# A change to a kernel

A Trainium2 kernel in raw Bass. Each change is traced through the code before it is run; then its result is given, and at the end why.

## The inputs

The reference program's inputs, by name, type and shape:

~~~text
x: float32 [3125, 256]
src: int32 [50000]
dst: int32 [50000]
L0_gnn_weight: float32 [256, 256]
L0_gnn_bias: float32 [256]
L1_gnn_W_conv: float32 [256, 128]
L1_gnn_b_conv: float32 [128]
L1_gnn_W_lin: float32 [128, 64]
L1_gnn_b_lin: float32 [64]
L1_gnn_W_dec1: float32 [64, 128]
L1_gnn_b_dec1: float32 [128]
L1_gnn_W_dec2: float32 [128, 256]
L1_gnn_b_dec2: float32 [256]
L2_gnn_W1: float32 [256, 256]
L2_gnn_b1: float32 [256]
L2_gnn_W2: float32 [256, 256]
L2_gnn_b2: float32 [256]
L2_gnn_a: float32 [1]
L3_gnn_W_gc: float32 [256, 256]
L3_gnn_b_gc: float32 [256]
L3_gnn_W_res: float32 [256, 256]
L3_gnn_b_res: float32 [256]
L3_gnn_Wg: float32 [256, 64]
L3_gnn_bg: float32 [64]
L3_gnn_w1: float32 [64, 256, 512]
L3_gnn_b1: float32 [64, 512]
L3_gnn_w2: float32 [64, 512, 256]
L3_gnn_b2: float32 [64, 256]
L3_gnn_gamma: float32 [256]
L3_gnn_beta: float32 [256]
~~~

## The kernel

This version passes the check below. Parts that the changes do not touch are left out, as marked.

~~~python
from contextlib import ExitStack
import concourse.bass as bass
from concourse import mybir
ALU = mybir.AluOpType
ACT = mybir.ActivationFunctionType
AX = mybir.AxisListType
F32 = mybir.dt.float32
F32R = mybir.dt.float32r
BF16 = mybir.dt.bfloat16
F16 = mybir.dt.float16
I32 = mybir.dt.int32
U32 = mybir.dt.uint32
U8 = mybir.dt.uint8
P = 128
TOP = 2
CAP = 1024
# ... lines 17 to 30 stand in the diff
        self.eng.wait_ge(self.sem, self.base + self.n)
def gnn_program(nc, A, out):
    x, src, dst = A["x"], A["src"], A["dst"]
    N, F = x.shape
    E = src.shape[0]
    T = (N + P - 1) // P
    NP = T * P
# ... lines 38 to 42 left out
    NE, _, H = A["L3_gnn_w1"].shape
    HT = H // P
    KF = F // P
    PARTS = 2
    BANK = 512
# ... lines 48 to 55 left out
    SPLIT = 5
    CUT = (T + 1) // 2 * P
    ROUND = 3
    TURNED = P + 2
    ROUNDS = -(-T // ROUND)
    MAXCH = TOP * N // P + NE
# ... lines 62 to 68 stand in the diff
    a_rev = nc.dram_tensor("counts_dst_on_rows", (T, P, T * P), F32, kind="Internal").ap()
# ... lines 70 to 76 stand in the diff
        sems = {}
        def S(name):
            if name not in sems:
                sems[name] = ctx.enter_context(nc.semaphore(name))
            return sems[name]
        X = sb("X", [P, T, F])
        blk = [sb(f"blk{n}", [P, T * P], F32R) for n in range(2)]
        rblk = sb("rblk", [P, T * P], F32R)
        identF = sb("identF", [P, P])
        identR = sb("identR", [P, TURNED], F32R)
        zrow = sb("zrow", [P, BANK], BF16)
        ones = sb("ones", [P, P])
# ... lines 89 to 100 left out
        bc = {k: sb("bc_" + k, [P, F]) for k in ("l0", "dec2", "h1", "h2", "gc", "res", "gam", "bet")}
# ... lines 102 to 113 left out
        order = sb("order", [32, 33], I32)
        heavy = sb("heavy", [1, 1], I32)
        totals = sb("totals", [P, 2])
        G = sb("G", [P, F])
# ... lines 118 to 134 left out
        vmask = sb("vmask", [P, P])
        iota_e = sb("iota_e", [P, NE])
        valid = sb("valid", [P, T])
        trash = sb("trash", [P, TOP, T])
        pcol = sb("pcol", [P, 1])
        etab = sb("etab", [1, P], I32)
# ... lines 141 to 147 stand in the diff
            return (v if dt == BF16 else v.bitcast(dt)), at + n * w
        region = ExitStack()
        def rg(name, shape, dt=F32):
            return region.enter_context(nc.sbuf_tensor(name, shape, dt))
# ... lines 152 to 158 left out
        at = 0
        iota_f, at = view(xsb, at, FW, F16)
        iota_p, at = view(xsb, at, P, F16)
        src_rows_i, at = view(xsb, at, EG * P, I32)
        dst_rows_i, at = view(xsb, at, EG * P, I32)
        src_rows, at = view(xsb, at, EG * P, F32)
        dst_rows, at = view(xsb, at, EG * P, F32)
        chunk_lo, at = view(xsb, at, EG * 32, F32)
        chunk_hi, at = view(xsb, at, EG * 32, F32)
        chunk_id, at = view(xsb, at, EG * P, F32)
        in_band, at = view(xsb, at, EG * P, F32)
        scr1, at = view(xsb, at, EG * P, F32)
        bandcol, at = view(xsb, at, 8, F32)
        bandrow, at = view(xsb, at, 5 * 32, F32)
        dcol, at = view(xsb, at, EG * P, F32)
        scol, at = view(xsb, at, EG * P, F32)
        fcol, at = view(xsb, at, EG * P, F32)
        srccol, at = view(xsb, at, EG * P, F32)
        icol, at = view(xsb, at, EG * P, I32)
        v, at = view(xsb, at, 2 * EG * P, F16)
        pairs_d = v.rearrange("p (c two) -> p c two", two=2)
        nodes, at = view(xsb, at, NP, F16)
# ... lines 181 to 186 left out
        one_s, at = view(xsa, 0, UNROLL * one_w, BF16)
        one_s = one_s.rearrange("p (b s) -> p b s", b=UNROLL)
        one_d, at = view(xsa, at, UNROLL * P, BF16)
# ... lines 190 to 196 left out
        X4 = rg("X4", [P, T, F])
        mx = rg("route", [P, 10240], BF16)
        over = ExitStack()
        region.close()
        mw = over.enter_context(nc.sbuf_tensor("expert_weights", [P, T * PARTS * F * 2], BF16))
        over.close()
        def cut(buf, at, shape, dt=F32):
            n = 1
            for s_ in shape:
                n *= s_
            v, at = view(buf, at, n, dt)
            if len(shape) == 2:
                v = v.rearrange("p (a b) -> p a b", a=shape[0])
            return v, at
        at = 0
        top_val, at = cut(mx, at, (T, 8))
        top_idx, at = cut(mx, at, (2 * TOP,))
        gap, at = cut(mx, at, (T,))
        keep, at = cut(mx, at, (TOP, T))
        slot, at = cut(mx, at, (TOP, T))
        above, at = cut(mx, at, (TOP,))
# ... lines 218 to 221 left out
        rooms, at = cut(mx, at, (2, NE))
        ends_at, at = cut(mx, at, (NE,))
        pages, at = cut(mx, at, (1,))
        new, at = cut(mx, at, (NE,))
        new_end, at = cut(mx, at, (NE,))
        of_page, at = cut(mx, at, (NE,))
        moved, at = cut(mx, at, (NE,))
        grown, at = cut(mx, at, (NE,))
        page_rows, at = cut(mx, at, (1,))
        taken, at = cut(mx, at, (NE,))
        so_far, at = cut(mx, at, (NE,))
        further, at = cut(mx, at, (NE,))
        past_room, at = cut(mx, at, (2, NE))
        rows_of, at = cut(mx, at, (NE,))
        picked, at = cut(mx, at, (TOP, NE))
        page_expert, at = cut(mx, at, (NE,))
        page_end, at = cut(mx, at, (1,))
        beyond, at = cut(mx, at, (1,))
# ... lines 240 to 246 stand in the diff
            at = 0
            for bufs, shape, n in lot:
                for _ in range(n):
# ... lines 250 to 265 stand in the diff
        pD, pD2 = [psum[:, 4, 0:F], psum[:, 5, 0:F]], [psum[:, 6, 0:F], psum[:, 7, 0:F]]
        plin, pdec, px4 = psum[0:HL, 5, 0:P], psum[:, 5, P:2 * P], psum[:, 5, 0:F]
        block = ctx.enter_context(nc.Block())
        PHASES = ["load", "table", "l0", "l1", "h1a", "h1b", "h2a", "h2b", "l3", "route", "experts",
# ... lines 270 to 313 left out
        def carry_wait(e):
            e.sem_inc(S("waits_carried"), 1)
        def nothing(i, par):
            pass
        def tiles(e, body):
            pipeline(e, [(0, body)])
        def pipeline(e, stages, whole=None, unrolled=False):
# ... lines 321 to 338 left out
        def sync_moe(e):
            def expert_of(c):
                return e.value_load(etab[0:1, bass.ds(c, 1)], min_val=0, max_val=NE - 1)
            def load_rows(c, n):
                e.dma_start(xin[n], xbuf[bass.ds(c * P, P), :]).then_inc(S(f"rows_in{n}"), 16)
# ... lines 344 to 353 left out
            for c in range(RING):
                load_w1(c, c)
                load_w2(c, c)
            phase_end(e, "l3")
            e.wait_ge(S("rows_zeroed"), 2 * 16 * (T - 3))
# ... lines 359 to 364 stand in the diff
            turns = e.value_load(nturn[0:1, 0:1], min_val=1, max_val=MAXCH // RING)
            with e.Fori(0, turns) as j:
                for n in range(RING):
                    c = RING * j + n
                    ex = expert_of(c + RING)
# ... lines 370 to 376 left out
            for n in range(RING):
                for name in ("rows_in", "w1_in", "w2_in", "b2_in"):
# ... lines 379 to 384 stand in the diff
                e.wait_ge(S("out_made"), (g + 1) * SPLIT)
                lo, hi = g * SPLIT, min((g + 1) * SPLIT, T - 1)
                e.dma_start(out[lo * P:hi * P, :].rearrange("(t p) f -> p t f", p=P), X4[:, lo:hi, :])\
                    .then_inc(S("out_stored"), 16)
                stores += 1
            e.dma_start(out[(T - 1) * P:N, :], X4[0:LAST, T - 1, :]).then_inc(S("out_stored"), 16)
            e.wait_ge(S("out_stored"), 16 * stores + 16)
        def pe_moe(e):
            for h in range(HT):
                mm = e.transpose(psum[:, 5, h * NE:(h + 1) * NE], b1rows[:, h * P:(h + 1) * P], identF[0:NE, 0:NE])
            mm.then_inc(S("b1_turned"), 1)
            e.wait_ge(S("chunk_experts"), 1)
            e.transpose(psum[0:1, 6, 0:P], ecol[:, 0:1], identF[:, :]).then_inc(S("chunk_experts_up"), 1)
            phase_end(e, "route")
            def turn(c, j, n, par):
                e.wait_ge(S(f"rows_in{n}"), 16 * j + 16)
                for k in range(KF):
                    mm = e.transpose(psum[:, par, k * P:(k + 1) * P], xin[n][:, k * P:(k + 1) * P], identF[:, :])
                mm.then_inc(S("chunk_turned"), 1)
            def hidden(c, j, n, par):
                e.wait_ge(S("chunk_copied"), c + 1)
                e.wait_ge(S(f"w1_in{n}"), 16 * j + 16)
                for h in range(HT):
                    for k in range(KF):
                        mm = e.matmul(psum[:, 2 + par, h * P:(h + 1) * P], w1s[n][:, k, h * P:(h + 1) * P],
                                      xTs[par][:, k * P:(k + 1) * P], start=(k == 0), stop=(k == KF - 1))
                mm.then_inc(S("hidden_summed"), 1)
            def rows_out(c, j, n, par):
# ... lines 413 to 415 left out
                for h in range(HT):
                    mm = e.matmul(psum[:, 4 + par, 0:F], hTs[par][:, h, :], w2s[n][:, h, :],
# ... lines 418 to 423 stand in the diff
            with e.Fori(0, turns) as j:
                for n in range(RING):
                    c = RING * j + n
                    par = n % 2
                    e.wait_ge(S("chunk_copied"), c + 1)
                    turn(c + 2, j + (n + 2) // RING, (n + 2) % RING, par)
                    e.wait_ge(S("gelu_made"), c)
# ... lines 431 to 446 stand in the diff
        def act_moe(e):
            e.wait_ge(S("top_gap"), 1)
            e.activation(gate[:, 1, :], gap, ACT.Exp).then_inc(S("top_exp"), 1)
            e.wait_ge(S("b1_turned"), 1)
            e.activation(b1T[:, :, :].rearrange("p h x -> p (h x)"), psum[:, 5, 0:HT * NE], ACT.Copy)\
# ... lines 452 to 454 left out
            def gelu(c, par):
                ex = e.value_load(etab[0:1, bass.ds(c, 1)], min_val=0, max_val=NE - 1)
                e.wait_ge(S("hidden_summed"), c + 1)
                for h in range(HT):
                    mm = e.activation(hTs[par][:, h, :], psum[:, 2 + par, h * P:(h + 1) * P], ACT.Gelu,
                                      bias=b1T[:, h, bass.ds(ex, 1)])
                mm.then_inc(S("gelu_made"), 1)
            turns = e.value_load(nturn[0:1, 0:1], min_val=1, max_val=MAXCH // RING)
            gelu(0, 0)
            with e.Fori(0, turns) as j:
                for n in range(RING):
                    c, par = RING * j + n, n % 2
# ... lines 467 to 482 stand in the diff
            st.done(e.tensor_scalar(eint[0:1, 0:1], pages[0:1, 0:1], float(RING - 1), None, ALU.add))
            st.done(e.tensor_scalar(nturn[0:1, 0:1], eint[0:1, 0:1], RING.bit_length() - 1, None,
                                    ALU.arith_shift_right))
            e.wait_ge(S("chunk_experts_up"), 1)
            st.done(e.tensor_copy(etab[0:1, :], psum[0:1, 6, 0:P]))
# ... lines 488 to 494 stand in the diff
            st.done(e.tensor_tensor(gate[:, 1, :], gate[:, 1, :], gate[:, 0, :], ALU.mult))
# ... lines 496 to 504 stand in the diff
            turns = e.value_load(nturn[0:1, 0:1], min_val=1, max_val=MAXCH // RING)
            with e.Fori(0, turns) as j:
                for n in range(RING):
                    c, par = RING * j + n, n % 2
# ... lines 509 to 511 left out
                    e.wait_ge(S(f"b2_in{n}"), 16 * j + 16)
                    e.wait_ge(S(f"rows_stored{n}"), 16 * j)
# ... lines 514 to 537 stand in the diff
            V3, G3 = [m[:, :].rearrange("p (k c) -> p k c", k=KF) for m in (V, G2)]
            st.done(e.tensor_scalar(V[:, :], psum[:, 1, 0:F], 1.0 / N, EPS, ALU.mult, ALU.add))
            st.done(e.tensor_tensor(V3, V3, diagonal, ALU.mult))
            e.tensor_reduce(bn_r[:, 0:KF], V3, AX.X, ALU.add).then_inc(S("bn_var"), 1)
            e.wait_ge(S("bn_rstd"), 1)
            e.tensor_tensor(G3, diagonal, bn_r[:, 0:KF].unsqueeze(2).to_broadcast(halves), ALU.mult)\
                .then_inc(S("bn_diagonal"), 1)
# ... lines 545 to 589 stand in the diff
            for g in range(T // SPLIT):
# ... lines 591 to 598 stand in the diff
            n = [0]
            def load(o, i):
                e.dma_start(o, i).then_inc(ld, 16)
# ... lines 602 to 610 left out
            e.wait_ge(ld, n[0])
# ... lines 612 to 629 left out
            load(col["a"][:, :], A["L2_gnn_a"].rearrange("(p a) -> p a", a=1).to_broadcast([P, 1]))
            def zero_rows(buf, c, n):
                e.dma_start(buf[bass.ds(c * P, n * P), :].rearrange("(p k) f -> p k f", p=P),
                            zrow[:, :].bitcast(F32).unsqueeze(1).to_broadcast([P, n, F]))\
# ... lines 634 to 640 stand in the diff
                    e.dma_start(blk[0][:, lo:hi].bitcast(F32), a_fwd[0:1, :, lo:hi].rearrange("a p c -> p (a c)"))\
# ... lines 642 to 682 left out
            def blocks(ph, mat, mat2, after=None):
# ... lines 684 to 697 left out
                if ph == "l0":
                    load_block(ph, mat, 1, 1)
                for i in range(2):
                    load_rest(ph, mat2, i)
# ... lines 702 to 708 stand in the diff
                load_rest(ph, mat2, T - 1)
# ... lines 710 to 719 left out
        def _(e):
# ... lines 721 to 723 left out
            for g in range(EG):
                e.transpose(psum[:, 0, g * P:(g + 1) * P], src_rows[:, g * P:(g + 1) * P], identF[:, :])
                mm = e.transpose(psum[:, 1, g * P:(g + 1) * P], dst_rows[:, g * P:(g + 1) * P], identF[:, :])
            mm.then_inc(S("edges_turned"), 1)
            e.wait_ge(S("chunk_ends"), 2)
            for g in range(EG):
                e.matmul(psum[0:32, 2, g * P:(g + 1) * P], chunk_lo[:, g * 32:(g + 1) * 32], identF[:, :],
                         start=True, stop=True)
                mm = e.matmul(psum[0:32, 3, g * P:(g + 1) * P], chunk_hi[:, g * 32:(g + 1) * 32], identF[:, :],
                              start=True, stop=True)
            mm.then_inc(S("chunk_rows"), 1)
            e.wait_ge(S("band_cols_ready"), 2)
            for k in range(2):
                mm = e.transpose(psum[0:1, 4, k * 32:(k + 1) * 32], bandcol[0:32, k:k + 1], identF[0:32, 0:32])
            mm.then_inc(S("band_rows_up"), 1)
            phase_end(e, "table")
            def chunks(b, par, ends, side):
                _, before, middle, upto = ends
# ... lines 742 to 745 left out
                def groups(lo, hi, by):
                    with e.Fori(lo, hi, by) as k:
                        for n in range(by):
# ... lines 749 to 752 left out
                            e.matmul(o, one_d[:, u, :], one_s[:, u, 0:FW + 1], start=False, stop=True,
                                     skip_group_check=True).then_inc(S("onehots_used"), 1)
                            e.matmul(psum[:, par, 0:BANK], zrow[:, 0:P], zrow[:, 0:BANK], start=False, stop=True,
                                     skip_group_check=True)
# ... lines 757 to 761 left out
            def turn_rounds(lo, hi):
                def do(b, par):
# ... lines 764 to 766 left out
                    for r in range(lo, hi):
                        e.wait_ge(S("band_turned"), TURNS * b + r)
                        s, tiles_ = turned_tiles(par, r)
                        for k, t in enumerate(tiles_):
                            o = k % 3 * TURNED
                            mm = e.matmul(psum[:, s + k // 3, o:o + TURNED], band_rows[par][:, t * P:(t + 1) * P],
                                          identR[:, :], start=True, stop=True)
                        mm.then_inc(S("band_transposed"), 1)
# ... lines 775 to 791 left out
            e.matmul(psum[:, 0, 0:2], ones[:, :], totals[:, :], start=True, stop=True).then_inc(S("edges_summed"), 1)
            e.wait_ge(S("heavy_known"), 1)
            is_heavy = e.value_load(heavy[0:1, 0:1], min_val=0, max_val=1)
            with e.If(is_heavy > 0):
                heavy_join(e, 1)
                with e.Fori(0, T) as b:
                    _, before, _, upto = groups_of(e, b)
# ... lines 799 to 803 left out
                    with e.Fori(before, upto) as k:
                        e.wait_ge(S("wide_ready"), (FIELDS + 1) * (k + 1))
                        for q in range(NB):
                            w = min(BANK, FIELDS * FW - q * BANK)
                            mm = e.matmul(psum[:, q, 0:w], one_d[:, 0, :], wide_s[:, q * BANK:q * BANK + w],
                                          start=False, stop=True, skip_group_check=True)
                        mm.then_inc(S("wide_used"), 1)
# ... lines 811 to 813 left out
                    for n in range(2):
                        for r in range(ROUNDS):
                            e.wait_ge(S("rest_turned"), 2 * ROUNDS * b + ROUNDS * n + r)
                            for t in range(r * ROUND, min(T, (r + 1) * ROUND)):
                                v = band_rows[n][:, t * P:(t + 1) * P]
                                e.matmul(psum[:, 7, 2 * t:2 * t + 2], v, identR[:, P:TURNED], start=False, stop=True,
                                         skip_group_check=True)
                                o = (t - r * ROUND) * TURNED
                                mm = e.matmul(psum[:, 0, o:o + TURNED], v, identR[:, :], start=True, stop=True)
                            mm.then_inc(S("rest_transposed"), 1)
                heavy_join(e, 2)
                heavy_join(e, 3)
            def aggregate(ph, XS, Fw, own, steps):
                def add(i, par, side):
# ... lines 828 to 835 left out
                    for k in range(T):
# ... lines 837 to 840 left out
                        mm = e.matmul(o, blk[n][:, k * P:(k + 1) * P], XS[:, k, :, 0:Fw],
                                      start=(k == 0), stop=(k == T - 1 and not own))
                        if (k + 1) * P == CUT:
                            mm.then_inc(S("half_used"), 1)
                        if k == 0:
                            with e.If(is_heavy > 0):
                                e.wait_ge(S("rest_in"), 16 * past(ph, "summed") + 16 * i + 16)
                                carry_wait(e)
# ... lines 849 to 857 left out
                    if own:
                        mm = e.matmul(o, identR[:, 0:P],
# ... lines 860 to 870 left out
            def turn(ph, need, sig, o, a, nt):
                def step(i, par):
                    e.wait_ge(S("tile_" + need), past(ph, need) + i + 1)
                    v = a[par] if isinstance(a, list) else a
                    for k in range(nt):
                        mm = e.transpose(o[:, k * P:(k + 1) * P], v[:, k * P:(k + 1) * P], identF[:, :])
# ... lines 877 to 1043 left out
        def _(e):
# ... lines 1045 to 1119 left out
            groups = words[0][0:1, 0:32]
# ... lines 1121 to 1169 left out
            def cut(b, par):
                e.wait_ge(S("words_read"), b + 1)
                if not (isinstance(b, int) and b < 1):
                    e.wait_ge(S("lower_cast"), 2 * b)
                    e.wait_ge(S("upper_cast"), b)
                for m, mask in enumerate(MASKS):
                    e.tensor_scalar(digits[:, m, :], words[par][:, 0:FW], mask, 3 * m, ALU.bitwise_and,
                                    ALU.logical_shift_right).then_inc(S("digits_cut"), 1)
# ... lines 1178 to 1207 left out
            with e.If(is_heavy > 0):
                heavy_join(e, 1)
                with e.Fori(0, T) as b:
                    chunk_loop(e.value_load(order[0:1, bass.ds(b, 1)], min_val=0, max_val=T - 1), wide, groups_of(e, b), 1, 3, UNROLL)
                    e.wait_ge(S("plane0_made"), b + 1)
                    e.tensor_tensor(band_rows[1][:, :], psum[:, :, :].rearrange("p b c -> p (b c)")[:, 0:NP],
                                    band_rows[0][:, :].bitcast(F32), ALU.subtract).then_inc(S("plane1_made"), 1)
# ... lines 1215 to 1226 left out
            def split_v(ph, a, XS, w, i):
                e.wait_ge(S("tile_part0"), past(ph, "part0") + i + 1)
                e.tensor_tensor(XS[:, bass.ds(i, 1), 1, 0:w].rearrange("p a f -> p (a f)"), a,
                                XS[:, bass.ds(i, 1), 0, 0:w].rearrange("p a f -> p (a f)").bitcast(F32),
                                ALU.subtract).then_inc(S("tile_part1"), 1)
# ... lines 1232 to 1236 left out
            def moments(ph, st, i, a):
                st.done(e.bn_stats(st6[:, :], a))
                carry_wait(e)
# ... lines 1240 to 1253 left out
            for t in range(T):
                if t % SPLIT == 0:
                    e.wait_ge(S("norms_ready"), t // SPLIT + 1)
                e.wait_ge(S("tile_part0"), t + 1)
                e.scalar_tensor_tensor(XSa[:, t, 1, :], X[:, t, :], nsrc[:, t:t + 1], XSa[:, t, 0, :].bitcast(F32),
                                       ALU.mult, ALU.subtract).then_inc(S("tile_part1"), 1)
            e.wait_ge(S("norms_ready"), T // SPLIT + 2)
# ... lines 1261 to 1267 stand in the diff
                st0.tile(i)
                e.wait_ge(S("tile_pre"), past("l0", "pre") + i + 1)
                st0.done(e.tensor_tensor(V[:, :], pD[par], bc["l0"][:, :], ALU.add))
                e.tensor_scalar(U[:, :], V[:, :], 0.0, None, ALU.min).then_inc(S("tile_negative"), 1)
                st0.done(e.scalar_tensor_tensor(R2[:, :], V[:, :], 0.0, row(X, i), ALU.max, ALU.add))
                e.wait_ge(S("tile_exped"), past("l0", "exped") + i + 1)
                st0.done(e.scalar_tensor_tensor(V[:, :], G2[:, :], -1.0, R2[:, :], ALU.add, ALU.add))
                layernorm("l0", st0, i, V[:, :], Xn[par])
            def l0_split(i, par):
                e.wait_ge(S("tile_proj"), past("l0", "proj") + i + 1)
                e.wait_ge(S("tile_part1"), past("l0", "part1") + i)
                e.tensor_scalar(V2[:, 0:HC], pD2[par][:, 0:HC], tcol(dis, i), None, ALU.mult)\
                    .then_inc(S("tile_scaled"), 1)
# ... lines 1281 to 1287 stand in the diff
                st1.tile(i)
                e.wait_ge(S("tile_pre"), past("l1", "pre") + i + 1)
                st1.done(e.tensor_tensor(V[:, :], pD[0], bc["dec2"][:, :], ALU.add))
                st1.done(e.tensor_tensor(V[:, :], V[:, :], row(X, i), ALU.add))
# ... lines 1292 to 1295 left out
            def hyperedge(ph):
                def body(i, par):
                    e.wait_ge(S("tile_part1"), past(ph, "part1") + i)
                    read_sum(ph, i, par, F, binv)
# ... lines 1300 to 1306 stand in the diff
                st2.done(e.tensor_tensor(V[:, :], V[:, :], bc["h1"][:, :], ALU.add))
                prelu(st2, G[:, :], V[:, :], U[:, :]).then_inc(S("tile_active"), 1)
            def h1b_split(i, par):
# ... lines 1310 to 1316 stand in the diff
                read_sum("h2b", i, par, F, dinv)
                st3.done(e.tensor_tensor(made[par], G[:, :], bc["h2"][:, :], ALU.add))
                st3.done(e.tensor_tensor(made[par], made[par], row(X, i), ALU.add))
# ... lines 1320 to 1323 left out
            def h2b_active(i, par):
                st3.done(prelu(st3, made[par], made[par], U[:, :]))
                st3.done(e.tensor_tensor(made[par], made[par], row(X, i), ALU.add))
                moments("h2b", st3, i, made[par])
            def h2b_split(i, par):
                e.wait_ge(S("tile_scaled"), past("h2b", "scaled") + i + 1)
# ... lines 1330 to 1336 stand in the diff
            e.memset(page_rows, float(P))
            st.done(e.tensor_scalar(ends_at, iota_e[:, :], float(P), float(P), ALU.mult, ALU.add))
# ... lines 1339 to 1345 left out
            def l3_x4(i, par):
                e.wait_ge(S("tile_pre"), past("l3", "pre") + i + 1)
                e.wait_ge(S("tile_x4_kept"), past("l3", "x4_kept") + i)
                e.tensor_tensor(V[:, :], pD[0], bc["gc"][:, :], ALU.add).then_inc(S("tile_x4_made"), 1)
            def l3_top(i, par):
                st4.tile(i)
# ... lines 1352 to 1356 left out
                carry_wait(e)
                st4.done(e.max(top_val[:, i, :], U[:, 0:NE]))
                carry_wait(e)
# ... lines 1360 to 1363 left out
                if i == T - 1:
                    e.tensor_scalar(picks[par], picks[par], valid[:, T - 1:T], None, ALU.mult).then_inc(S("picks_valid"), 1)
# ... lines 1366 to 1369 left out
            def l3_slots(i, par):
# ... lines 1371 to 1378 left out
                e.tensor_tensor(rows_of, rank, room, ALU.subtract).then_inc(S("ranks_read"), 1)
# ... lines 1380 to 1390 left out
                if i == T - 1:
                    e.tensor_scalar(slot[:, :, i], slot[:, :, i], beyond, None, ALU.add).then_inc(S("picks_valid"), 1)
                    e.wait_ge(S("picks_valid"), 2)
                st5.done(e.scalar_tensor_tensor(above, slot[:, :, i], 0.0, trash[:, :, i], ALU.is_lt, ALU.mult))
                e.tensor_tensor(slot_to[:, :, i], slot[:, :, i], above, ALU.max).then_inc(S("slots_ready"), 1)
# ... lines 1396 to 1402 stand in the diff
            e.wait_ge(S("pool_cleared"), 1)
            e.affine_select(out=identF[:, :], in_=identF[:, :], compare_op=ALU.not_equal, fill=1.0, base=0,
                            pattern=[[-1, P]], channel_multiplier=1).then_inc(S("ident_set"), 1)
            e.iota(iota_f, [[1, FW]], base=0, channel_multiplier=0, allow_small_or_imprecise_dtypes=True)\
# ... lines 1407 to 1416 left out
            for m in (triB, vmask):
                e.memset(m[:, :], 1.0).then_inc(S("masks_set"), 1)
            e.memset(valid[:, :], 1.0).then_inc(S("masks_set"), 1)
            e.wait_ge(S("masks_set"), 3)
            e.affine_select(out=triB[:, :], in_=triB[:, :], compare_op=ALU.is_gt, fill=0.0, base=0,
                            pattern=[[1, P]], channel_multiplier=-1).then_inc(S("masks_set"), 1)
            e.affine_select(out=vmask[:, :], in_=vmask[:, :], compare_op=ALU.is_ge, fill=0.0, base=LAST - 1,
                            pattern=[[0, P]], channel_multiplier=-1).then_inc(S("masks_set"), 1)
            e.affine_select(out=valid[:, :], in_=valid[:, :], compare_op=ALU.is_ge, fill=0.0, base=N - 1,
                            pattern=[[-P, T]], channel_multiplier=-1).then_inc(S("masks_set"), 1)
            e.iota(iota_e[:, :], [[1, NE]], base=0, channel_multiplier=0, allow_small_or_imprecise_dtypes=True)\
# ... lines 1428 to 1437 stand in the diff
            e.sem_inc(S("band_turned"), 1)
            def cast(b, par):
                e.wait_ge(S("words_read"), b + 1)
                carry_wait(e)
                e.tensor_copy(indeg[:, bass.ds(band_of(b, par), 1)], words[par][:, FW:FW + 1]).then_inc(S("degree_kept"), 1)
# ... lines 1443 to 1445 left out
                carry_wait(e)
                for m in range(2):
                    e.wait_ge(S("digits_cut"), len(MASKS) * b + m + 1)
                    carry_wait(e)
# ... lines 1450 to 1467 left out
            e.wait_ge(S("norms_ready"), T // SPLIT + 2)
            def norm_tile(ph, lag):
                def body(i, par):
                    e.wait_ge(S("tile_moments"), past(ph, "moments") + i + 1)
                    carry_wait(e)
# ... lines 1473 to 1481 left out
            norm_tile("l0", 2)
# ... lines 1483 to 1491 left out
            def l3_scatter(i, par):
                e.wait_ge(S("slots_ready"), i + 1)
                e.wait_ge(S("tile_x4_kept"), past("l3", "x4_kept") + i + 1)
# ... lines 1495 to 1500 stand in the diff
                e.tensor_tensor(moved, new, further, ALU.mult).then_inc(done, 1)
                e.tensor_tensor(rooms, rooms, taken.unsqueeze(1).to_broadcast([P, TOP, NE]), ALU.subtract).then_inc(done, 1)
                e.tensor_tensor(grown, new, page_rows.to_broadcast([P, NE]), ALU.mult).then_inc(done, 1)
# ... lines 1504 to 1531 left out
~~~

## The check

Each version is built for the chip and then run in the instruction-level simulator with its race detector on. The run must end, and the outputs must be finite and agree with the reference within bounds. A version can fail by a data race, a semaphore race, a deadlock, NaN or inf, wrong values, a read of memory that it has not written, or a refusal by the build. The simulator fills memory that was never written with NaN and refuses most reads of bytes that still belong to an earlier tile.

## Change 1, to the kernel above

~~~diff
--- before.py
+++ after.py
@@ -17,14 +17,15 @@
 EPS = 1e-05
 FAR = 8191
 FALL = 65536.0
+LOADS = 32
 PAGE_STEPS = 7
 RING = 4
 class Steps:
-    def __init__(self, eng, sem, per_tile=0):
-        self.eng, self.sem, self.per_tile, self.base, self.n = eng, sem, per_tile, 0, 0
+    def __init__(self, eng, sem, per_tile=0, past=0):
+        self.eng, self.sem, self.per_tile, self.past, self.base, self.n = eng, sem, per_tile, past, past, 0
     def tile(self, i):
         assert self.n in (0, self.per_tile), (self.n, self.per_tile)
-        self.base, self.n = i * self.per_tile, 0
+        self.base, self.n = self.past + i * self.per_tile, 0
     def done(self, ins):
         self.n += 1
         ins.then_inc(self.sem, 1)
@@ -62,7 +63,7 @@
     MAXCH = -(-MAXCH // RING) * RING
     ZROWS = -(-(MAXCH + RING) // (T - 3))
     NCH = MAXCH + RING
-    YCH = ZROWS * (T - 3)
+    YROWS = -(-(1 + TOP * NP) // (P * (T - 3)))
     TRASH = NCH * P
     assert FIELDS * FW >= N and FW == 4 * 87 and FW + 1 < BANK and T % 2 == 1 and T % SPLIT == 0 and NCH <= P and F == 256 and HC == P
     a_fwd = nc.dram_tensor("counts_src_on_rows", (T, P, T * P), F32, kind="Internal").ap()
@@ -70,7 +71,8 @@
     a_fwd2 = nc.dram_tensor("rests_src_on_rows", (T, P, T * P), F32, kind="Internal").ap()
     a_rev2 = nc.dram_tensor("rests_dst_on_rows", (T, P, T * P), F32, kind="Internal").ap()
     xbuf = nc.dram_tensor("expert_rows_in", (TRASH + TOP * NP, F), F32, kind="Internal").ap()
-    ybuf = nc.dram_tensor("expert_rows_out", (YCH * P, F), F32, kind="Internal").ap()
+    ybuf = nc.dram_tensor("expert_rows_out", (YROWS * (T - 3) * P, F), F32, kind="Internal").ap()
+    ids = nc.dram_tensor("pick_of_row", (TRASH + TOP * NP, 1), F32, kind="Internal").ap()
     with ExitStack() as ctx:
         def sb(name, shape, dt=F32):
             return ctx.enter_context(nc.sbuf_tensor(name, shape, dt))
@@ -141,7 +143,10 @@
         nturn = sb("nturn", [1, 1], I32)
         gate = sb("gate", [P, TOP, T])
         slot_to = sb("slot_to", [P, TOP, T], U32)
-        slot_from = sb("slot_from", [P, TOP, T], U32)
+        pick_id = sb("pick_id", [P, TOP, T])
+        pick_rows = sb("pick_rows", [P, P])
+        pick_of = sb("pick_of", [P, P], U32)
+        pick_col = [sb(f"pick_col{n}", [P, 1], U32) for n in range(RING)]
         def view(buf, at, n, dt):
             w = 2 if dt in (F32, I32, U32) else 1
             v = buf[:, at:at + n * w]
@@ -240,7 +245,7 @@
         ecol, at = cut(mx, at, (2,))
         eint, at = cut(mx, at, (2,), I32)
         assert at <= 10240
-        w1s, w2s, xin, xTs, hTs, yout, b2s, ring = ([] for _ in range(8))
+        w1s, w2s, xin, xTs, hTs, yout, b2s = ([] for _ in range(7))
         for base, lot, room in ((mw, ((w1s, (KF, H), RING), (w2s, (HT, F), RING)), T * PARTS * F * 2),
                                 (mx, ((xin, (F,), RING), (yout, (F,), RING), (b2s, (F,), RING), (xTs, (F,), 2),
                                       (hTs, (HT, P), 2)), 10240)):
@@ -250,16 +255,16 @@
                     v, at = cut(base, at, shape)
                     bufs.append(v)
             assert at <= room
-        for n in range(4):
-            v, _ = cut(mw, 2 * n * TOP * F, (TOP, F))
-            ring.append(v)
-        at = 8 * TOP * F
-        SQ, at = cut(mw, at, (T, F))
-        out_stats, at = cut(mw, at, (T, 6))
-        out_mv, at = cut(mw, at, (T, 2))
-        out_r, at = cut(mw, at, (T,))
-        bn_r, at = cut(mw, at, (KF,))
-        assert at <= T * PARTS * F * 2
+        picked_rows = mw[:, :].bitcast(F32).rearrange("p (t k f) -> p t k f", t=T, k=TOP)
+        at = 0
+        sums_of, at = cut(mx, at, (T // SPLIT, F))
+        squares_of, at = cut(mx, at, (T // SPLIT, F))
+        out_stats, at = cut(mx, at, (T, 6))
+        out_mv, at = cut(mx, at, (T, 2))
+        out_r, at = cut(mx, at, (T,))
+        out_shift, at = cut(mx, at, (T,))
+        bn_r, at = cut(mx, at, (KF,))
+        assert at <= 10240
         psum = ctx.enter_context(nc.psum_tensor("psum", [P, 8, BANK], F32))
         agg = [psum[:, 0, :], psum[:, 1, :]]
         pT, pT2 = psum[:, 2, 0:F], psum[:, 3, 0:F]
@@ -359,6 +364,7 @@
             carry_wait(e)
             e.wait_ge(S("experts_known"), 1)
             phase_end(e, "route")
+            e.dma_start(pick_rows[0:NCH, :], ids[0:NCH * P, :].rearrange("(c p) a -> c (p a)", p=P)).then_inc(S("inputs_loaded"), 16)
             for c in range(RING):
                 load_rows(c, c)
                 load_b2(c, c)
@@ -379,6 +385,13 @@
                     e.wait_ge(S(f"{name}{n}"), 16 * turns + 16)
             carry_wait(e)
             phase_end(e, "experts")
+            for g in range(T // SPLIT):
+                lo, hi = g * SPLIT, (g + 1) * SPLIT
+                e.dma_start(picked_rows[:, lo:hi, :, :].rearrange("p t k f -> p t (k f)"),
+                            ybuf[1 + TOP * lo * P:1 + TOP * hi * P, :].rearrange("(t p k) f -> p t (k f)", t=SPLIT, p=P))\
+                    .then_inc(S(f"outs_in{g}"), 16)
+            for g in range(T // SPLIT):
+                e.wait_ge(S(f"outs_in{g}"), 16)
             phase_end(e, "combine")
             stores = 0
             for g in range(T // SPLIT):
@@ -418,6 +431,8 @@
                                   start=(h == 0), stop=(h == HT - 1))
                 mm.then_inc(S("chunk_summed"), 1)
             turns = e.value_load(nturn[0:1, 0:1], min_val=1, max_val=MAXCH // RING)
+            e.wait_ge(S("inputs_loaded"), 16 * (LOADS + 2))
+            e.transpose(psum[:, 6, 0:P], pick_rows[:, :], identF[:, :]).then_inc(S("ids_turned"), 1)
             turn(0, 0, 0, 0)
             turn(1, 0, 1, 1)
             hidden(0, 0, 0, 0)
@@ -431,16 +446,11 @@
                     hidden(c + 1, j + (n + 1) // RING, (n + 1) % RING, 1 - par)
                     rows_out(c, j, n, par)
             phase_end(e, "experts")
-            for n in range(2):
-                e.matmul(psum[:, n, 0:F], zrow[:, 0:P], zrow[:, 0:F], start=True, stop=True)
-            for n, (name, buf) in enumerate((("combined", X4), ("squared", SQ))):
-                with e.Fori(0, T - 1) as t:
-                    e.wait_ge(S(name), t + 1)
-                    r = buf[:, bass.ds(t, 1), :].rearrange("p a f -> p (a f)")
-                    e.matmul(psum[:, n, 0:F], ones[:, :], r, start=False, stop=True, skip_group_check=True)
-                e.wait_ge(S(name), T)
-                e.matmul(psum[:, n, 0:F], vmask[:, :], buf[:, T - 1, :], start=False, stop=True,
-                         skip_group_check=True).then_inc(S("bn_summed"), 1)
+            for n, (name, buf) in enumerate((("combined", sums_of), ("squares_added", squares_of))):
+                for g in range(T // SPLIT):
+                    e.wait_ge(S(name), g + 1)
+                    mm = e.matmul(psum[:, n, 0:F], ones[:, :], buf[:, g, :], start=(g == 0), stop=(g == T // SPLIT - 1))
+                mm.then_inc(S("bn_summed"), 1)
             e.wait_ge(S("bn_diagonal"), 1)
             e.matmul(psum[:, 2, 0:F], ones[:, :], G2[:, :], start=True, stop=True).then_inc(S("bn_spread"), 1)
             phase_end(e, "combine")
@@ -467,16 +477,28 @@
                     e.wait_ge(S("chunk_summed"), c)
                     gelu(c + 1, 1 - par)
             phase_end(e, "experts")
-            def square(t, par):
-                e.wait_ge(S("centred"), t + 1)
-                e.activation(SQ[:, bass.ds(t, 1), :].rearrange("p a f -> p (a f)"),
-                             X4[:, bass.ds(t, 1), :].rearrange("p a f -> p (a f)"), ACT.Square)\
-                    .then_inc(S("squared"), 1)
-            tiles(e, square)
+            for t in range(T):
+                if t % SPLIT == 0:
+                    e.wait_ge(S(f"outs_in{t // SPLIT}"), 16)
+                for k in range(TOP):
+                    v = picked_rows[:, t, k, :]
+                    e.activation(v, v, ACT.Copy, scale=gate[:, k, t:t + 1]).then_inc(S("picks_scaled"), 1)
+            for g in range(T // SPLIT):
+                lo, hi = g * SPLIT, (g + 1) * SPLIT
+                e.wait_ge(S("centred"), g + 1)
+                if hi == T:
+                    hi -= 1
+                    e.activation(picked_rows[:, hi, 1, :], X4[:, hi, :], ACT.Square, scale=valid[:, hi:hi + 1])\
+                        .then_inc(S("squared"), 1)
+                e.activation(picked_rows[:, lo:hi, 1, :], X4[:, lo:hi, :], ACT.Square).then_inc(S("squared"), 1)
             phase_end(e, "combine")
-        def dve_moe(e):
+            for g in range(T // SPLIT):
+                e.wait_ge(S("out_shift"), g + 1)
+                for t in range(g * SPLIT, (g + 1) * SPLIT):
+                    e.activation(X4[:, t, :], X4[:, t, :], ACT.Identity, scale=out_r[:, t:t + 1], bias=out_shift[:, t:t + 1])\
+                        .then_inc(S("out_made"), 1)
+        def dve_moe(e, st):
             phase_end(e, "l3")
-            st = Steps(e, S("dve_route"))
             e.wait_ge(S("page_steps"), PAGE_STEPS * T)
             st.done(e.tensor_tensor(page_expert, page_expert, iota_e[:, :], ALU.mult))
             e.tensor_reduce(ecol[:, 0:1], page_expert, AX.X, ALU.add).then_inc(S("chunk_experts"), 1)
@@ -488,7 +510,6 @@
             e.sem_inc(S("experts_known"), 1)
             e.tensor_tensor(gap, top_val[:, :, 1], top_val[:, :, 0], ALU.subtract).then_inc(S("top_gap"), 1)
             st.done(e.tensor_scalar(keep, slot, 0.0, None, ALU.is_ge))
-            st.done(e.tensor_scalar(slot_from[:, :, :], slot, 0.0, None, ALU.max))
             e.wait_ge(S("top_exp"), 1)
             st.done(e.tensor_scalar(gap, gate[:, 1, :], 1.0, None, ALU.add))
             st.done(e.reciprocal(gate[:, 0, :], gap))
@@ -496,9 +517,12 @@
             for k in range(TOP):
                 st.done(e.tensor_tensor(gate[:, k, :], gate[:, k, :], keep[:, k, :], ALU.mult))
             phase_end(e, "route")
+            st.done(e.tensor_scalar(X4[:, T - 1, :], X4[:, T - 1, :], valid[:, T - 1:T], None, ALU.mult))
             def copy_turned(c, par):
                 e.wait_ge(S("chunk_turned"), c + 1)
                 e.tensor_copy(xTs[par], psum[:, par, 0:F]).then_inc(S("chunk_copied"), 1)
+            e.wait_ge(S("ids_turned"), 1)
+            e.tensor_copy(pick_of[:, :], psum[:, 6, 0:P]).then_inc(S("picks_known"), 1)
             e.sem_inc(S("chunk_made"), 2)
             copy_turned(0, 0)
             copy_turned(1, 1)
@@ -514,24 +538,29 @@
                     e.tensor_tensor(yout[n], psum[:, 4 + par, 0:F], b2s[n], ALU.add)\
                         .then_inc(S("chunk_made"), 1)
             phase_end(e, "experts")
-            st = Steps(e, S("dve_bn"))
-            for t in range(T):
-                r = ring[t % 4]
-                e.wait_ge(S(f"gathered{t % 4}"), 32 * (t // 4) + 32)
-                st.done(e.scalar_tensor_tensor(X4[:, t, :], r[:, 0, :], gate[:, 0, t:t + 1], X4[:, t, :],
-                                               ALU.mult, ALU.add))
-                e.scalar_tensor_tensor(X4[:, t, :], r[:, 1, :], gate[:, 1, t:t + 1], X4[:, t, :],
-                                       ALU.mult, ALU.add).then_inc(S("combined"), 1)
-                if t % SPLIT == SPLIT - 1:
-                    b = slice(t + 1 - SPLIT, t + 1)
-                    st.done(e.tensor_tensor(X[:, b, :], X[:, b, :],
-                                            bc["bet"][:, :].unsqueeze(1).to_broadcast([P, SPLIT, F]), ALU.add))
-            e.wait_ge(S("combined"), T)
+            groups = [slice(g * SPLIT, (g + 1) * SPLIT) for g in range(T // SPLIT)]
+            def over_tiles(v):
+                return v.rearrange("p t f -> p f t")
+            for g, b in enumerate(groups):
+                e.wait_ge(S("picks_scaled"), TOP * SPLIT * (g + 1))
+                y0, y1 = picked_rows[:, b, 0, :], picked_rows[:, b, 1, :]
+                st.done(e.tensor_tensor(y0, y0, y1, ALU.add))
+                st.done(e.tensor_tensor(X4[:, b, :], X4[:, b, :], y0, ALU.add))
+                e.tensor_reduce(sums_of[:, g, :], over_tiles(X4[:, b, :]), AX.X, ALU.add).then_inc(S("combined"), 1)
+            e.wait_ge(S("combined"), len(groups))
             e.wait_ge(S("bn_summed"), 1)
             st.done(e.tensor_scalar(G[:, :], psum[:, 0, 0:F], 1.0 / N, None, ALU.mult))
-            for t in range(T):
-                e.tensor_tensor(X4[:, t, :], X4[:, t, :], G[:, :], ALU.subtract).then_inc(S("centred"), 1)
-            e.wait_ge(S("centred"), T)
+            def add_squares(g):
+                e.wait_ge(S("squared"), g + 1 + (g == len(groups) - 1))
+                e.tensor_reduce(squares_of[:, g, :], over_tiles(picked_rows[:, groups[g], 1, :]), AX.X, ALU.add)\
+                    .then_inc(S("squares_added"), 1)
+            for g, b in enumerate(groups):
+                e.tensor_tensor(X4[:, b, :], X4[:, b, :], G[:, :].unsqueeze(1).to_broadcast([P, SPLIT, F]), ALU.subtract)\
+                    .then_inc(S("centred"), 1)
+                if g:
+                    add_squares(g - 1)
+            e.wait_ge(S("centred"), len(groups))
+            add_squares(len(groups) - 1)
             e.wait_ge(S("bn_summed"), 2)
             halves = [P, KF, P]
             diagonal = identF[:, :].unsqueeze(1).to_broadcast(halves)
@@ -545,45 +574,41 @@
             e.wait_ge(S("bn_spread"), 1)
             st.done(e.tensor_tensor(U[:, :], psum[:, 2, 0:F], bc["gam"][:, :], ALU.mult))
             phase_end(e, "combine")
-            stf = Steps(e, S("dve_out"))
-            for g in range(T // SPLIT + 1):
-                if g < T // SPLIT:
+            for g in range(T // SPLIT):
+                if True:
                     b = slice(g * SPLIT, (g + 1) * SPLIT)
-                    stf.done(e.tensor_tensor(X4[:, b, :], X4[:, b, :],
+                    st.done(e.tensor_tensor(X4[:, b, :], X4[:, b, :],
                                              U[:, :].unsqueeze(1).to_broadcast([P, SPLIT, F]), ALU.mult))
-                    stf.done(e.tensor_tensor(X4[:, b, :], X4[:, b, :], X[:, b, :], ALU.add))
+                    st.done(e.tensor_tensor(X4[:, b, :], X4[:, b, :], X[:, b, :], ALU.add))
                     for t in range(g * SPLIT, (g + 1) * SPLIT):
                         e.bn_stats(out_stats[:, t, :], X4[:, t, :]).then_inc(S("out_statted"), 1)
                     for t in range(g * SPLIT, (g + 1) * SPLIT):
                         e.wait_ge(S("out_statted"), t + 1)
                         e.bn_aggr(out_mv[:, t, :], out_stats[:, t, :]).then_inc(S("out_moments"), 1)
-                if g:
-                    e.wait_ge(S("out_moments"), g * SPLIT)
-                    e.wait_ge(S("out_rstd"), g)
-                    for t in range((g - 1) * SPLIT, g * SPLIT):
-                        e.tensor_scalar(X4[:, t, :], X4[:, t, :], out_mv[:, t, 0:1], out_r[:, t:t + 1],
-                                        ALU.subtract, ALU.mult).then_inc(S("out_made"), 1)
         def pool_moe(e):
             phase_end(e, "l3")
-            e.wait_ge(S("rows_scattered"), 16 * TOP * T)
+            e.wait_ge(S("rows_scattered"), 2 * 16 * TOP * T)
             phase_end(e, "route")
+            for g in range(T // SPLIT):
+                b = slice(g * SPLIT, (g + 1) * SPLIT)
+                e.tensor_tensor(X[:, b, :], X[:, b, :], bc["bet"][:, :].unsqueeze(1).to_broadcast([P, SPLIT, F]), ALU.add)
+            e.wait_ge(S("picks_known"), 1)
             turns = e.value_load(nturn[0:1, 0:1], min_val=1, max_val=MAXCH // RING)
             with e.Fori(0, turns) as j:
                 for n in range(RING):
                     c, par = RING * j + n, n % 2
+                    e.wait_ge(S(f"rows_stored{n}"), 16 * j)
+                    carry_wait(e)
+                    e.tensor_copy(pick_col[n][:, :], pick_of[:, bass.ds(c, 1)]).then_inc(S("pick_taken"), 1)
+                    e.wait_ge(S("pick_taken"), c + 1)
                     e.wait_ge(S("chunk_made"), c + 3)
-                    e.dma_start(ybuf[bass.ds(c * P, P), :], yout[n]).then_inc(S(f"rows_stored{n}"), 16)
+                    carry_wait(e)
+                    e.indirect_dma_start(out=ybuf, out_offset=bass.IndirectOffsetOnAxis(ap=pick_col[n][:, 0:1], axis=0),
+                                         in_=yout[n], in_offset=None).then_inc(S(f"rows_stored{n}"), 16)
             for n in range(RING):
                 e.wait_ge(S(f"rows_stored{n}"), 16 * turns)
             carry_wait(e)
             phase_end(e, "experts")
-            for t in range(T):
-                if t >= 4:
-                    e.wait_ge(S("combined"), t - 3)
-                for k in range(TOP):
-                    e.indirect_dma_start(out=ring[t % 4][:, k, :], out_offset=None, in_=ybuf,
-                                         in_offset=bass.IndirectOffsetOnAxis(ap=slot_from[:, k, t:t + 1], axis=0))\
-                        .then_inc(S(f"gathered{t % 4}"), 16)
             e.wait_ge(S("bn_var"), 1)
             e.tensor_tensor(bn_r[:, 0:KF], bn_r[:, 0:KF], mhalf[:, 0:KF], ALU.pow).then_inc(S("bn_rstd"), 1)
             phase_end(e, "combine")
@@ -591,8 +616,12 @@
                 b = slice(g * SPLIT, (g + 1) * SPLIT)
                 e.wait_ge(S("out_moments"), (g + 1) * SPLIT)
                 e.tensor_scalar(out_r[:, b], out_mv[:, b, 1], EPS, None, ALU.add).then_inc(S("out_eps"), 1)
-                e.wait_ge(S("out_eps"), g + 1)
+                e.wait_ge(S("out_eps"), 2 * g + 1)
                 e.tensor_tensor(out_r[:, b], out_r[:, b], mhalf[:, b], ALU.pow).then_inc(S("out_rstd"), 1)
+                e.tensor_scalar(out_shift[:, b], out_mv[:, b, 0], -1.0, None, ALU.mult).then_inc(S("out_eps"), 1)
+                e.wait_ge(S("out_rstd"), g + 1)
+                e.wait_ge(S("out_eps"), 2 * g + 2)
+                e.tensor_tensor(out_shift[:, b], out_shift[:, b], out_r[:, b], ALU.mult).then_inc(S("out_shift"), 1)
         @block.sync
         def _(e):
             ld = S("inputs_loaded")
@@ -634,7 +663,10 @@
                     .then_inc(S("rows_zeroed"), 16)
             phase_end(e, "load")
             phase_end(e, "table")
-            e.wait_ge(ld, n[0])
+            e.dma_start(ids[0:NCH * P, :].rearrange("(p c) a -> p (c a)", p=P), zrow[:, 0:2 * NCH].bitcast(F32))\
+                .then_inc(ld, 16)
+            assert n[0] == 16 * LOADS
+            e.wait_ge(ld, 16 * (LOADS + 1))
             def first_block():
                 e.wait_ge(S("cols_stored_0"), 16)
                 for h, (lo, hi) in enumerate(HALVES):
@@ -702,7 +734,8 @@
                 with e.Fori(1, T // 2) as j:
                     for par in range(2):
                         if ph in ("l0", "l3"):
-                            zero_rows(xbuf if ph == "l0" else ybuf, (2 * j + par - 2) * ZROWS, ZROWS)
+                            rows = ZROWS if ph == "l0" else YROWS
+                            zero_rows(xbuf if ph == "l0" else ybuf, (2 * j + par - 2) * rows, rows)
                         load_block(ph, mat, 2 * j + par, par, past(ph, "summed") + 2 * j + par - 1)
                         load_rest(ph, mat2, 2 * j + par)
                 load_block(ph, mat, T - 1, 0, past(ph, "summed") + T - 2)
@@ -1261,7 +1294,7 @@
             def run(ph, stages):
                 pipeline(e, stages, unrolled=True)
                 phase_end(e, ph)
-            st0 = Steps(e, S("steps_l0"), 4)
+            st0 = Steps(e, S("tile_steps"), 4, 0 * T)
             def l0_sum(i, par):
                 read_sum("l0", i, par, F, ndst)
             def l0_norm(i, par):
@@ -1281,7 +1314,7 @@
                 e.wait_ge(S("tile_scaled"), past("l0", "scaled") + i + 1)
                 split_v("l0", V2[:, 0:HC], XSb, HC, i)
             run("l0", [(1, l0_sum), (2, l0_norm), (4, l0_split)])
-            st1 = Steps(e, S("steps_l1"), 3)
+            st1 = Steps(e, S("tile_steps"), 3, 4 * T)
             def l1_sum(i, par):
                 read_sum("l1", i, par, HC, dis)
             def l1_norm(i, par):
@@ -1300,7 +1333,7 @@
                     split_v(ph, G[:, :], XSb, F, i)
                 run(ph, [(1, body)])
             hyperedge("h1a")
-            st2 = Steps(e, S("steps_h1b"), 2)
+            st2 = Steps(e, S("tile_steps"), 2, 7 * T)
             def h1b(i, par):
                 st2.tile(i)
                 read_sum("h1b", i, par, F, dinv, V)
@@ -1310,7 +1343,7 @@
                 split_v("h1b", pD2[par], XSa, F, i)
             run("h1b", [(1, h1b), (2, h1b_split)])
             hyperedge("h2a")
-            st3 = Steps(e, S("steps_h2b"), 6)
+            st3 = Steps(e, S("tile_steps"), 6, 9 * T)
             made = (V[:, :], V2[:, :])
             def h2b_sum(i, par):
                 st3.tile(i)
@@ -1330,7 +1363,7 @@
                 split_v("h2b", G2[:, :], XSa, F, i)
             run("h2b", [(1, h2b_sum), (2, h2b_norm), (1, h2b_active), (2, h2b_split)])
             st.done(e.tensor_tensor(bc["gc"][:, :], bc["gc"][:, :], bc["res"][:, :], ALU.add))
-            st4 = Steps(e, S("steps_l3"), 4)
+            st4 = Steps(e, S("tile_steps"), 4, 15 * T)
             e.memset(rooms[:, 0, :], float(P))
             e.memset(rooms[:, 1, :], float(CAP))
             e.memset(pages, float(NE))
@@ -1396,7 +1429,7 @@
                 e.wait_ge(S("slots_ready"), i + 1)
                 e.scalar_tensor_tensor(of_page, new_end, page_end, new, ALU.is_equal, ALU.mult).then_inc(S("pages_opened"), 1)
             pipeline(e, [(1, l3_sum), (2, l3_x4), (3, l3_top), (4, l3_slots)], unrolled=True)
-            dve_moe(e)
+            dve_moe(e, st)
         @block.gpsimd
         def _(e):
             e.memset(identF[:, :], 0.0).then_inc(S("pool_cleared"), 1)
@@ -1428,10 +1461,13 @@
                 .then_inc(S("masks_set"), 1)
             e.iota(trash[:, :, :], [[NP, TOP], [P, T]], base=TRASH, channel_multiplier=1,
                    allow_small_or_imprecise_dtypes=True).then_inc(S("masks_set"), 1)
+            e.iota(pick_id[:, :, :], [[1, TOP], [TOP * P, T]], base=1, channel_multiplier=TOP,
+                   allow_small_or_imprecise_dtypes=True).then_inc(S("masks_set"), 1)
+            e.memset(pick_rows[:, :], 0.0).then_inc(S("masks_set"), 1)
             e.iota(pcol[:, :], [[0, 1]], base=0, channel_multiplier=1, allow_small_or_imprecise_dtypes=True)\
                 .then_inc(S("masks_set"), 1)
             e.wait_ge(S("iotas_set"), 5)
-            e.wait_ge(S("masks_set"), 9)
+            e.wait_ge(S("masks_set"), 11)
             phase_end(e, "load")
             phase_end(e, "table")
             e.sem_inc(S("onehots_used"), UNROLL)
@@ -1495,6 +1531,8 @@
                 for k in range(TOP):
                     e.indirect_dma_start(out=xbuf, out_offset=bass.IndirectOffsetOnAxis(ap=slot_to[:, k, i:i + 1], axis=0),
                                          in_=X4[:, i, :], in_offset=None).then_inc(S("rows_scattered"), 16)
+                    e.indirect_dma_start(out=ids, out_offset=bass.IndirectOffsetOnAxis(ap=slot_to[:, k, i:i + 1], axis=0),
+                                         in_=pick_id[:, k, i:i + 1], in_offset=None).then_inc(S("rows_scattered"), 16)
             def l3_pages(i, par):
                 e.wait_ge(S("pages_opened"), i + 1)
                 done = S("page_steps")
~~~

### Trace

1. The diff in order, without judgement.
   - `Steps` gains `past`; `LOADS = 32` is added.
   - `YCH` gives way to `YROWS`; `ybuf` is resized and a DRAM tensor `ids` is added.
   - `slot_from` goes; `pick_id`, `pick_rows`, `pick_of` and `pick_col` come.
   - `ring` and `SQ` go; `picked_rows` covers `mw`; the statistics move to `mx`.
   - Sync loads `pick_rows` and later `picked_rows` (`outs_in{g}`).
   - PE transposes the ids into bank 6 and sums group partials.
   - ACT scales the picks, squares, and makes the output.
   - DVE reduces groups; Pool adds `bet`, scatters `yout` and computes `out_shift`.
   - Sync zeroes `ids`; `ybuf` zeroing uses `YROWS`.
   - `st0` to `st4` share `tile_steps`.
   - Pool builds `pick_id` and `pick_rows`, and scatters `ids`.

2. Does the shared `tile_steps` break a count? The sizes per tile are 4, 3, 2, 6, 4, so the running offsets are 0, 4T, 7T, 9T, 15T, exactly those passed. `st1` at tile 0 waits for 4T+1 at its first `done`, which needs all 4T of `st0`, on the same engine and earlier. The first base is `past`, and `tile(i)` gives `past + i*per_tile`. The assert in `tile` rejects a wrong per-tile count on the next tile. `dve_moe(e, st)` continues the outer `st` with its own running count. The numbers agree.

3. Does `inputs_loaded` reach its new thresholds? `n[0]` is asserted as 512. The `ids` zeroing makes 528, which is `16 * (LOADS + 1)`, and sync waits for it. The `pick_rows` load makes 544, which is what PE awaits as `16 * (LOADS + 2)`. Every earlier increment has landed before the last DMA is issued, so 544 means that one DMA.

4. Who writes `ids` before it is read? `ids[0:NCH*P]` receives zeros as [128, NCH] from `zrow[:, 0:2*NCH].bitcast(F32)`; NCH ≤ 128 gives at most 256 BF16 columns of 512. Its wait precedes the later phases, so the layer-3 scatter comes after. Pool waits `2 * 16 * TOP * T`, matching four DMAs per tile, before `phase_end(e, "route")`, and sync reads `ids` after that phase. The body of `phase_end` is left out; it is taken as the barrier that the kernel uses it for. Rows at or above TRASH take rejected picks and are never read.

5. Do ids and rows agree? The iota gives 1 + k + 256t + 2p. The read `(t p k)` from row 1 + 256·lo gives 1 + 256t + 2p + k. For t=0, p=0, k=1 both are 2; for the last tile, p=127, k=1, both are 256T. The values are exact in fp32. `YROWS*(T-3)*P` covers 1 + 256T rows by its ceiling. The loop `Fori(1, T // 2)` with two halves makes T−3 calls of `YROWS`, so every row is zeroed and `rows_zeroed` keeps its total. A dropped or padded pick therefore reads zeros, and its gate is zero through `keep`.

6. Is `pick_rows` fully written before its transpose? Pool's memset writes all 128 rows, counted in `masks_set` 11 (9 plus two new), and the DMA fills NCH of them. PE then writes bank 6. Its earlier content was taken into `etab` by `st.done` before the route phase ended. DVE copies only after `ids_turned`. The expert loop shows banks 0 to 5, so no bank is shared.

7. Can `pick_col[n]` be overwritten under a scatter? On trip j Pool waits `rows_stored{n}` ≥ 16·j first. For c=0 that is 0; for c=4, n=0, it is 16. The copy increments `pick_taken`, and the wait c+1 holds the DMA until the offsets are there. `chunk_made` c+3 allows for the initial 2. DVE's own wait on 16·j protects `yout[n]`. All four slots close.

8. Is the scatter to row 0 a race? Empty rows carry id 0, so chunks c and c+1 can both write `ybuf` row 0 with up to four DMAs in flight. The Trainium skill states that DMAs on one queue are not ordered and that among duplicate indices one write lands. No load reads row 0: the first read starts at row 1. The values are finite, because `xbuf` is zeroed. Nothing in the code orders these writes, so a detector that follows actual destination rows could report it. How it treats indirect destinations is not printed, while concurrent scatters into `xbuf` use unique rows and settle nothing. This stays an open risk.

9. Are Pool's uncounted `X` additions seen by DVE? They have no increment, but the later `pick_taken` copies follow on Pool. Each Q7 core is strict FIFO, and an instruction completes when all eight cores finish, so the awaited `pick_taken` covers them. DVE reads `X` after the combine phase. The cover holds.

10. Combine on `mw` and `mx`: `picked_rows` needs T·2·256 fp32, exactly `T * PARTS * F * 2` BF16 units. Sync drained the prefetches at `16 * turns + 16` before the experts phase ended. ACT scales in order t, k, so DVE's wait of 10(g+1) names group g's ten picks. Squares overwrite slot 1 only after `centred` g+1, later on DVE than the completed y0+y1. For the last group two `squared` increments meet `g + 1 + 1`. `sums_of` and `squares_of` are written under `combined` and `squares_added` before PE reads them.

11. Padding: X4's last tile is multiplied by `valid`, its picks are zero, and its square takes `scale=valid`. The plain `ones` matmul is then right without `vmask`. `bn_summed` 1 releases the mean in bank 0 while PE goes on to bank 1, so no bank is shared.

12. Output: Pool's `out_eps` values are 2g+1 and 2g+2; `out_shift` = −mean·rstd, and ACT computes x·rstd + shift, the LayerNorm that was removed from DVE. `out_shift` g+1 follows `out_rstd` and the moments, so `bn_stats` has read X4 before ACT overwrites it. `out_made` reaches (g+1)·5 per group for the stores. Scale and bias as [P,1] pointers suit ScalarE, which takes per-partition operands.

13. Semaphores: with T=25 twelve names come and twelve go, so the limit is not pressed further. SBUF grows by about 1 KiB; the total cannot be formed.

14. Weighing: all counts, indices and phases close. The riskiest new access is the shared row 0 of `ybuf`, which only the fact that no load reads it makes harmless; a strict detector would call it a data race. The forecast is a pass with that reservation.

Verdict before the run: it passes the check (chance of passing: 66 in 100).

### Result

The version failed with a data race.

~~~text
RaceCondition: Single-core race (core 0)
WRITE(expert_rows_out) without proper synchronization with prior op WRITE(expert_rows_out) that updates rows_stored0 to 16, but this WRITE only waited on rows_stored0 >= 0. Both are SDMA packets (numbered per (queue, engine) ring, over the whole run, in the order their producers registered them): prior is packets on SWDGE queue 0 (qPoolDynamic) engines 6,7,8,9,10,11,12,13,14,15 (#100 on engine 0); current is packets on SWDGE queue 0 (qPoolDynamic) engines 0,1,2,3,4,5,6,7,8,9,10,11,12,13,14,15 (#102 on engine 0): the two DMAs spray these bytes over their engines differently (or the simulator do [cut]
Prior Instruction I-25387 :  PL DMACopy out=[dt.float32@expert_rows_out_set:[[256, 8448], [1, 256]]] in=[dt.float32@route_set+1024:[[5120, 128], [1, 256]], dt.uint32@pick_col0_set:[[1, 128], [1, 1]], R[Pool_last_index_25385]] queue=qPoolDynamic mode=Copy oob_is_err=True cce_op=AluOpType.bypass single_packet=False ant_dge_precooked=False  update:S[rows_stored0]+=16
Current Instruction I-25419 :  PL DMACopy out=[dt.float32@expert_rows_out_set:[[256, 8448], [1, 256]]] in=[dt.float32@route_set+1536:[[5120, 128], [1, 256]], dt.uint32@pick_col2_set:[[1, 128], [1, 1]], R[Pool_last_index_25417]] queue=qPoolDynamic mode=Copy oob_is_err=True cce_op=AluOpType.bypass single_packet=False ant_dge_precooked=False  update:S[rows_stored2]+=16
~~~

## Trying a fix

Step 8 found this fault. The update of `rows_stored0` to 16 belongs to the chunk 0 scatter; the chunk 2 scatter, which updates `rows_stored2`, waited only for `rows_stored0` >= 0. Both send empty rows to row 0. The message is cut after "the simulator do".

~~~diff
--- before.py
+++ after.py
@@ -64,5 +64,5 @@
     ZROWS = -(-(MAXCH + RING) // (T - 3))
     NCH = MAXCH + RING
-    YROWS = -(-(1 + TOP * NP) // (P * (T - 3)))
+    YROWS = -(-(RING * P + TOP * NP) // (P * (T - 3)))
     TRASH = NCH * P
     assert FIELDS * FW >= N and FW == 4 * 87 and FW + 1 < BANK and T % 2 == 1 and T % SPLIT == 0 and NCH <= P and F == 256 and HC == P
@@ -147,4 +147,5 @@
         pick_rows = sb("pick_rows", [P, P])
         pick_of = sb("pick_of", [P, P], U32)
+        spare_rows = sb("spare_rows", [P, RING])
         pick_col = [sb(f"pick_col{n}", [P, 1], U32) for n in range(RING)]
         def view(buf, at, n, dt):
@@ -389,5 +390,5 @@
                 lo, hi = g * SPLIT, (g + 1) * SPLIT
                 e.dma_start(picked_rows[:, lo:hi, :, :].rearrange("p t k f -> p t (k f)"),
-                            ybuf[1 + TOP * lo * P:1 + TOP * hi * P, :].rearrange("(t p k) f -> p t (k f)", t=SPLIT, p=P))\
+                            ybuf[RING * P + TOP * lo * P:RING * P + TOP * hi * P, :].rearrange("(t p k) f -> p t (k f)", t=SPLIT, p=P))\
                     .then_inc(S(f"outs_in{g}"), 16)
             for g in range(T // SPLIT):
@@ -523,5 +524,8 @@
                 e.tensor_copy(xTs[par], psum[:, par, 0:F]).then_inc(S("chunk_copied"), 1)
             e.wait_ge(S("ids_turned"), 1)
-            e.tensor_copy(pick_of[:, :], psum[:, 6, 0:P]).then_inc(S("picks_known"), 1)
+            e.tensor_tensor(pick_of[:, :].rearrange("p (a n) -> p a n", n=RING),
+                            psum[:, 6, 0:P].rearrange("p (a n) -> p a n", n=RING),
+                            spare_rows[:, :].unsqueeze(1).to_broadcast([P, P // RING, RING]), ALU.max)\
+                .then_inc(S("picks_known"), 1)
             e.sem_inc(S("chunk_made"), 2)
             copy_turned(0, 0)
@@ -1462,5 +1466,7 @@
             e.iota(trash[:, :, :], [[NP, TOP], [P, T]], base=TRASH, channel_multiplier=1,
                    allow_small_or_imprecise_dtypes=True).then_inc(S("masks_set"), 1)
-            e.iota(pick_id[:, :, :], [[1, TOP], [TOP * P, T]], base=1, channel_multiplier=TOP,
+            e.iota(spare_rows[:, :], [[P, RING]], base=0, channel_multiplier=1, allow_small_or_imprecise_dtypes=True)\
+                .then_inc(S("masks_set"), 1)
+            e.iota(pick_id[:, :, :], [[1, TOP], [TOP * P, T]], base=RING * P, channel_multiplier=TOP,
                    allow_small_or_imprecise_dtypes=True).then_inc(S("masks_set"), 1)
             e.memset(pick_rows[:, :], 0.0).then_inc(S("masks_set"), 1)
@@ -1468,5 +1474,5 @@
                 .then_inc(S("masks_set"), 1)
             e.wait_ge(S("iotas_set"), 5)
-            e.wait_ge(S("masks_set"), 11)
+            e.wait_ge(S("masks_set"), 12)
             phase_end(e, "load")
             phase_end(e, "table")
~~~

Empty rows now go to row n * P + p, one per slot and partition; real picks start at RING * P, so the maximum keeps them. Only a slot's own earlier scatter shares its spare rows, and `rows_stored{n}` >= 16 * j orders that. `YROWS` stays 3 with T = 25. `spare_rows` costs 16 bytes per partition and `masks_set` rises to 12. A later fault in the combine phase may have been hidden. Chance of passing: 77 in 100.

The patched version passed the check.

The run confirms that the added `ALU.max` and the moved pick rows remove the race and show no second fault; the patched version was not run on a chip, and no hunk was tested alone. The patch cures the fault: the waits stay as they were, so the four slots may still overlap. It gives up 16 bytes per partition for `spare_rows` and one more increment of `masks_set`. The printed lines show no other scatter with a common default row.

## Why change 1 failed

The rule comes from the Trainium skill's DMA page: sharing one queue does not order a later write after an earlier write; a wait for the earlier DMA's full completion count before the later one is issued does. Two scatters that neither a wait on a completion count nor an explicit drain orders therefore need distinct destinations. Before the change, `ybuf[bass.ds(c * P, P), :]` gave each chunk its own rows, and no wait between slots was needed. The message does not show harm on a chip: the rows that were sent to row 0 are never loaded, because the loads begin at row 1.

The trace in hindsight. Step 8 found the place and then let it go: "This stays an open risk", and step 14 relied on "only the fact that no load reads it makes harmless". The check, however, lists "a data race" as a failure in itself, so an unread destination does not excuse two unordered writes. Step 8 had already recorded that nothing orders them and that up to four DMAs are in flight. What it left open was whether the detector follows the rows of an indirect destination. The patched version answers that: its scatters keep the same waits but go to distinct rows, and it passes. The concurrent scatters into `xbuf` pass with unique rows and no wait between the two of a tile, which speaks against a detector that takes the whole tensor as the destination; whether writes to a shared row are reported, they could not settle.

To carry over. When a chunked store becomes an indirect scatter with a default index for unused rows, check that the default rows are distinct across all DMAs that neither a wait on a completion count nor an explicit drain orders; a row that nobody reads is still a write-write race for the checker.
